# A change to a kernel

A Trainium2 kernel in raw Bass. Each change is traced through the code before it is run; then its result is given, and at the end why.

## The inputs

From the reference program:

~~~python
kernel_name = 'mk_flamingo_gated_d1_seqx_r4_c4e83a'
~~~

The reference program's inputs, by name, type and shape:

~~~text
x: float32 [8, 512, 256]
ctx_1024: float32 [8, 512, 256]
g_xattn: float32 [1]
g_ffn: float32 [1]
L0_xattn_Wq: float32 [256, 256]
L0_xattn_Wk: float32 [256, 256]
L0_xattn_Wv: float32 [256, 256]
L0_xattn_Wo: float32 [256, 256]
L0_ffn_Wg: float32 [256, 8]
L0_ffn_bg: float32 [8]
L0_ffn_W1: float32 [8, 256, 256]
L0_ffn_b1: float32 [8, 256]
L0_ffn_W2: float32 [8, 256, 256]
L0_ffn_b2: float32 [8, 256]
~~~

## The kernel

This version passes the check below. Parts that the changes do not touch are left out, as marked.

~~~python
from contextlib import ExitStack
import concourse.bass as bass
from concourse import mybir
ALU = mybir.AluOpType
ACT = mybir.ActivationFunctionType
AX = mybir.AxisListType
F32 = mybir.dt.float32
BF16 = mybir.dt.bfloat16
I32 = mybir.dt.int32
U32 = mybir.dt.uint32
P = 128
D = 256
KC = D // P
H = 16
EPS = 1e-5
GB = 4
T8 = 8
T_DVE = 2
E = 8
DE = D + E
RING = 8
ROW = D + 4
C_ID, C_TRI, C_MASK, C_REV, C_BASE, C_TRI8 = 0, P, 2 * P, 2 * P + 8, 2 * P + 16, 2 * P + 24
C_TOK = C_TRI8 + 64
C_NUM = C_TOK + 32
C_BLK = C_NUM + E * 32
C_END = C_BLK + 2
def wait(eng, sem, value):
    if isinstance(value, int) and value <= 0:
        return
    eng.wait_ge(sem, value)
def wait_apart(eng, sem, value, passed):
    if isinstance(value, int) and value <= 0:
        return
    eng.wait_ge(sem, value)
    eng.sem_inc(passed, 1)
class Steps:
    def __init__(self, eng, sem, call, per_call):
        self.eng, self.sem, self.base, self.per, self.at = eng, sem, call * per_call, per_call, 0
    def then(self, ins, passed=None):
        ins.then_inc(self.sem, 1)
        self.at += 1
        assert self.at <= self.per
        if passed is None:
            self.eng.wait_ge(self.sem, self.base + self.at)
        else:
            wait_apart(self.eng, self.sem, self.base + self.at, passed)
def flamingo_block(nc, x, x_t, ctx_t, g_x, g_f, w_kv, w_qg, w_o, wo_t, bg, w1b, w2, b2, consts, out):
# ... lines 49 to 57 left out
    rows = nc.dram_tensor("routed_rows", (E * region, ROW), F32).ap()
    with ExitStack() as stack:
        def sb(name, shape, dt=F32):
            return stack.enter_context(nc.sbuf_tensor("sb_" + name, shape, dt))
        def ps(name, shape):
            return stack.enter_context(nc.psum_tensor("ps_" + name, shape, F32))
        def sem(name):
            return stack.enter_context(nc.semaphore(name))
# ... lines 66 to 190 left out
        def slots(eng, pre, slot):
            pre()
            slot(0, 0)
            slot(1, 1)
            with eng.Fori(1, pairs // 2 - 1) as turn:
                slot(2 * turn, 0)
                slot(2 * turn + 1, 1)
            for k in range(pairs - 2, pairs):
                slot(k, k % 2)
        def has(k, shift):
            return not isinstance(k, int) or 0 <= k + shift < pairs
        def block_slots(eng, slot, skew):
            with eng.Fori(1, blocks // RING) as turn:
                for q in range(RING):
                    slot(RING * turn + q, q, turn)
            for b in range(blocks - blocks % RING, blocks + skew):
                slot(b, b % RING, b // RING)
        def divide(eng, n, s):
            if s == 0:
                eng.wait_ge(rt_done, n + 1)
                wait(eng, ot_done, n)
            ins = eng.tensor_tensor(cn[:, s], om[:, s, :, 0:H],
                                    rt[:, s, 0:H].unsqueeze(1).broadcast_to([P, H, H]), ALU.mult)
            if s == 1:
                ins.then_inc(cn_done, 1)
        def fetch_w1(eng, b, q):
            ex = eng.value_load(tab[0:1, 1, bass.ds(b, 1)], min_val=0, max_val=E - 1)
            wait(eng, gelu_done, b - RING + 1)
            eng.dma_start(w1_sb[q][:], w1b[bass.ds(ex, 1)].rearrange("a p f -> p (a f)")).then_inc(w1_in[q], 16)
        def act_fetches(b, q):
            return q % 2 == 1 and not (isinstance(b, int) and b < RING)
        @block.sync
        def _(sp):
            def load_x(n):
                sp.wait_ge(x_in, 16 * n)
                sp.dma_start(x_sb[:, bass.ds(2 * n, 2), :], x_v[:, bass.ds(2 * n, 2), :]).then_inc(x_in, 16)
            def load(n):
                if has(n, 1):
                    load_x(n + 1)
                sp.wait_ge(v_done, n)
                sp.dma_start(ct[:].rearrange("p a b c -> p (a b c)"),
                             ctx_t[bass.ds(n, 1)].rearrange("a p f -> p (a f)")).then_inc(ct_in, 16)
                sp.wait_ge(q_done, n)
                sp.dma_start(xt[:].rearrange("p a b c -> p (a b c)"),
                             x_t[bass.ds(n, 1)].rearrange("a p f -> p (a f)")).then_inc(xt_in, 16)
# ... lines 236 to 258 left out
            def fetch(b, q, turn):
                row = sp.value_load(tab[0:1, 0, bass.ds(b, 1)], min_val=0, max_val=(E - 1) * region + tokens)
                wait(sp, yf_done, b - RING + 1)
                sp.dma_start(xb[q][:], rows[bass.ds(row, P), :]).then_inc(xb_in[q], 16)
                if not act_fetches(b, q):
                    fetch_w1(sp, b, q)
# ... lines 265 to 275 left out
        def _(pe):
            def project(src, w, dst, width, done):
                for s in range(2):
                    for kc in range(KC):
                        last = pe.matmul(dst[:, s * 512:s * 512 + width] if width > D else dst[:, s * D:(s + 1) * D],
                                         lhsT=src[:, kc, s, :], rhs=w[:, kc, :],
                                         start=(kc == 0), stop=(kc == KC - 1))
                    if done is wo_done:
                        last.then_inc(done, 1)
                if done is not wo_done:
                    last.then_inc(done, 1)
            def pr_read(n, out_sem):
                if isinstance(n, int) and n < 3:
                    wait(pe, out_sem, n)
                else:
                    pe.wait_ge(res_step, 4 * (n - 3) + 2)
            def project_k(n):
                pe.wait_ge(ct_in, 16 * (n + 1))
                pr_read(n, yk_out)
                project(ct, wkv[:, 0], pr[:, 512:1024], D, k_done)
            def project_v(n):
                pr_read(n, yv_out)
                project(ct, wkv[:, 1], pr[:, 0:512], D, v_done)
            def project_q(n):
                pe.wait_ge(xt_in, 16 * (n + 1))
                wait(pe, qn_done, n)
                wait(pe, yq_out, n)
                wait(pe, rank_read, n - 2)
                project(xt, wqg_c, qg, DE, q_done)
            def transpose_y(y, bank, done):
                for g in range(GB):
                    last = pe.transpose(tr[bank][:, g * P:(g + 1) * P],
                                        y[:, T8 * g:T8 * (g + 1), :].rearrange("p t h -> p (t h)"), ident)
                last.then_inc(done, 1)
            def transpose_k(n):
                pe.wait_ge(yk_out, n + 1)
                wait(pe, qt_out, n)
                transpose_y(y_k, 0, kt_done)
            def transpose_v(n):
                pe.wait_ge(yv_out, n + 1)
                wait(pe, vt_out, n)
                wait(pe, ot_out, n - 1)
                transpose_y(y_v, 1, vt_done)
            def transpose_q(n):
                pe.wait_ge(yq_out, n + 1)
                pe.wait_ge(kt_out, n + 1)
                wait(pe, at_out, 2 * n - 1)
                transpose_y(y_q, 0, qt_done)
# ... lines 324 to 338 left out
            def transpose_a(n, s, more):
                pe.wait_ge(exp_done, 2 * n + s + 1)
                if more:
                    pe.wait_ge((kt_out, vt_out)[s], n + 2)
                elif s == 1:
                    pe.wait_ge(ot_out, n)
                for g in range(GB):
                    last = pe.transpose(tr[s][:, g * P:(g + 1) * P],
                                        pe_x[:, s, g * P:(g + 1) * P], ident)
                last.then_inc(at_done, 1)
            def values(n, s):
                pe.wait_ge(vb_done, n + 1)
                pe.wait_ge(at_out, 2 * n + s + 1)
                for g in range(GB):
                    for c in range(4):
                        i = (g * 4 + c) * 2 + s
                        q = s * 512 + g * P
                        last = pe.matmul(so[32 * c:32 * c + H, q:q + P], lhsT=at[:, s, g, c, :],
                                         rhs=vb[:, i, :, :].rearrange("p t h -> p (t h)"),
                                         start=True, stop=True)
                last.then_inc(av_done, 1)
            def transpose_o(n, bank):
                pe.wait_ge(cn_done, n + 1)
                for kc in range(KC):
                    for s in range(2):
                        q = (kc * 2 + s) * P
                        last = pe.transpose(bank[:, q:q + P],
                                            cn[:, s, 8 * kc:8 * kc + 8, :].rearrange("p h i -> p (h i)"), ident)
                last.then_inc(ot_done, 1)
            def project_o(n, more):
                pe.wait_ge(ot_out, n + 1)
                if more:
                    pe.wait_ge(yv_out, n + 3)
                    pe.wait_ge(yk_out, n + 3)
                project(ot, wog, pr, DE, wo_done)
            def ranks(n):
                pe.wait_ge(oh_done, n + 1)
                rhs = oh_b[:].rearrange("p s e -> p (s e)")
                pe.matmul(rank_ps[:, 0:2 * E], lhsT=tri[:], rhs=rhs, start=True, stop=True)
                pe.matmul(rank_ps[:, 2 * E:4 * E], lhsT=ones[:], rhs=rhs, start=True, stop=True).then_inc(rank_done, 1)
# ... lines 379 to 435 left out
            def transpose_b(b, i):
                pe.wait_ge(xbn_done, b + 1)
                wait(pe, xbt_out, b - 1)
                for kc in range(KC):
                    last = pe.transpose(tr[i][:, kc * P:(kc + 1) * P], xbn[i][:, kc * P:(kc + 1) * P], ident)
                last.then_inc(xbt_done, 1)
# ... lines 442 to 454 left out
            def layer2(b, i):
                ex = pe.value_load(tab[0:1, 1, bass.ds(b, 1)], min_val=0, max_val=E - 1)
                pe.wait_ge(gelu_done, b + 1)
                wait(pe, yb_done, b - 1)
                if isinstance(b, int) and b < 2:
                    pe.wait_ge(res_step, 4 * last_pair + b + 1)
                for ic in range(KC):
                    last = pe.matmul(pr[:, 512 * i:512 * i + D], lhsT=ht[i][:, ic, :],
                                     rhs=w2_sb[:, bass.ds(ex, 1), ic, :].rearrange("p a d -> p (a d)"),
                                     start=(ic == 0), stop=(ic == KC - 1))
                last.then_inc(y_done, 1)
            def expert_slot(b, q, turn):
                i = q % 2
                known = isinstance(b, int)
                if not known or b < blocks:
                    layer1(b, q, turn)
                if not known or b > 0:
                    layer2(b - 1, 1 - i)
                if not known or b + 2 < blocks:
                    transpose_b(b + 2, i)
# ... lines 475 to 483 left out
            for b in range(1, RING):
# ... lines 485 to 489 left out
                else:
                    expert_slot(b, b, 0)
                if b == RING - 2:
                    pe.wait_ge(lap_done, 1)
                    pe.matmul(qg[:, 0:32], lhsT=ones[:], rhs=lap_d[:], start=True, stop=True).then_inc(lap_spread, 1)
            block_slots(pe, expert_slot, 1)
        @block.scalar
        def _(act):
            def scale_q(n):
                act.wait_ge(q_done, n + 1)
                act.wait_ge(ln_pow, n + 1)
                wait(act, yq_out, n)
                for s in range(2):
                    last = act.activation(q_n[:, s, :], qg[:, 512 * s:512 * s + D], ACT.Copy, scale=rstd[:, s:s + 1])
                last.then_inc(qn_done, 1)
            def copy_qt(n):
                act.wait_ge(qt_done, n + 1)
                wait(act, score_done, 2 * n)
                act.copy(qt[:].rearrange("p a b -> p (a b)"), tr[0][:]).then_inc(qt_out, 1)
            def copy_kt(n):
                act.wait_ge(kt_done, n + 1)
                wait(act, kb_done, 2 * n)
                act.copy(kt[:].rearrange("p a b -> p (a b)"), tr[0][:]).then_inc(kt_out, 1)
            def copy_vt(n):
                act.wait_ge(vt_done, n + 1)
                wait(act, vb_done, n)
                act.copy(vt[:].rearrange("p a b -> p (a b)"), tr[1][:]).then_inc(vt_out, 1)
            def spread(dst, src, first, end):
                for t in range(first, end):
                    last = act.activation(dst[:, :, t, :], src[:], ACT.Copy, scale=cst[:, C_MASK + t:C_MASK + t + 1])
                return last
            def spread_k(n, first, end):
                if first == T_DVE:
                    wait(act, score_done, 2 * n)
                    act.wait_ge(kt_out, n + 1)
                last = spread(kb, kt, first, end)
                if end == T8:
                    last.then_inc(kb_done, 1)
            def spread_v(n, first, end):
                if first == 0:
                    wait(act, av_done, 2 * n)
                    act.wait_ge(vt_out, n + 1)
                last = spread(vb, vt, first, end)
                if end == T8:
                    last.then_inc(vb_done, 1)
            def exps(n, s):
                act.wait_ge(sub_done, 2 * n + s + 1)
                act.activation(pe_x[:, s, :], pe_x[:, s, :], ACT.Exp, scale=float(H) ** -0.5).then_inc(exp_done, 1)
            def copy_at(n, s):
                act.wait_ge(at_done, 2 * n + s + 1)
                wait(act, av_done, 2 * n)
                act.copy(at[:, s].rearrange("p g c i -> p (g c) i"),
                         tr[s][:].rearrange("p (q w) -> p q w", w=32)[:, :, 0:H]).then_inc(at_out, 1)
            def copy_ot(n, bank):
                act.wait_ge(ot_done, n + 1)
                wait(act, wo_done, 2 * n)
                act.copy(ot[:].rearrange("p a b c -> p (a b c)"), bank).then_inc(ot_out, 1)
# ... lines 547 to 577 left out
            def pre():
                copy_kt(0)
                spread_k(0, T_DVE, 5)
                scale_q(0)
                spread_k(0, 5, T8)
                copy_vt(0)
                copy_qt(0)
                act.wait_ge(gate_in, 48)
                act.activation(tg[:], gates[:], ACT.Tanh).then_inc(tanh_ok, 1)
            slots(act, pre, slot)
            def expert_slot(b, q, turn):
                i = q % 2
                known = isinstance(b, int)
                if not known or b < blocks:
                    gelu(b, q)
                if not known or b + 2 < blocks:
                    copy_xbt(b + 2, i)
                ahead = 3
                if (not known or b + ahead < blocks) and act_fetches(b + ahead, (q + ahead) % RING):
                    fetch_w1(act, b + ahead, (q + ahead) % RING)
            def gelu(b, q):
                i = q % 2
                act.wait_ge(h_done, b + 1)
                wait(act, y_done, b - 1)
                for ic in range(KC):
                    last = act.activation(ht[i][:, ic, :], so[:, 512 * i + ic * P:512 * i + (ic + 1) * P], ACT.Gelu,
                                          bias=w1_sb[q][:, KC * D + ic:KC * D + ic + 1])
                last.then_inc(gelu_done, 1)
            def copy_xbt(b, i):
                act.wait_ge(xbt_done, b + 1)
                wait(act, h_done, b - 1)
                act.copy(xbt[i][:].rearrange("p a b -> p (a b)"), tr[i][:, 0:KC * P]).then_inc(xbt_out, 1)
# ... lines 610 to 615 left out
            for b in range(1, RING):
                if b == RING - 2:
                    act.wait_ge(tab_done, 2)
                expert_slot(b, b, 0)
            block_slots(act, expert_slot, 0)
        @block.vector
        def _(dve):
            def stats_x_1(n):
                dve.wait_ge(x_in, 16 * (n + 1))
                for s in range(2):
                    last = dve.bn_stats(st[:, s, :], x_sb[:, bass.ds(2 * n + s, 1), :].rearrange("p a d -> p (a d)"))
                last.then_inc(ln_step, 1)
            def stats_x_2(n):
                wait_apart(dve, ln_step, 2 * n + 1, passed_dve)
                for s in range(2):
                    last = dve.bn_aggr(mv[:, s, :], st[:, s, :])
                last.then_inc(ln_step, 1)
            def stats_x_3(n):
                dve.wait_ge(ln_step, 2 * n + 2)
                wait(dve, ln_pow, n)
                dve.tensor_scalar(ve[:], mv[:, :, 1], EPS, None, ALU.add).then_inc(ln_var, 1)
            def turn_k(n):
                dve.wait_ge(k_done, n + 1)
                wait(dve, kt_done, n)
                dve.transpose(y_k[:].rearrange("p t h -> p h t"),
                              pr[:, 512:1024].rearrange("p (s h i) -> p h s i", s=2, h=H)).then_inc(yk_out, 1)
            def turn_v(n):
                dve.wait_ge(v_done, n + 1)
                wait(dve, vt_done, n)
                dve.transpose(y_v[:].rearrange("p t j -> p j t"),
                              pr[:, 0:512].rearrange("p (s h j) -> p j s h", s=2, h=H)).then_inc(yv_out, 1)
            def turn_q(n):
                dve.wait_ge(qn_done, n + 1)
                dve.tensor_copy(xg[:, bass.ds(n, 1)].rearrange("p a s e -> p (a s) e"),
                                qg[:].rearrange("p (s c) -> p s c", s=2)[:, :, D:DE])
                wait(dve, qt_done, n)
                dve.transpose(y_q[:].rearrange("p t h -> p h t"),
                              q_n[:].rearrange("p s (h i) -> p h s i", h=H)).then_inc(yq_out, 1)
            def spread_k(n):
                dve.wait_ge(kt_out, n + 1)
                wait(dve, score_done, 2 * n)
                for t in range(T_DVE):
                    last = dve.tensor_scalar(kb[:, :, t, :], kt[:], cst[:, C_MASK + t:C_MASK + t + 1], None, ALU.mult)
                last.then_inc(kb_done, 1)
            def scores_of(s):
                return so[:, 512 * s:512 * (s + 1)].rearrange("p (t j) -> p t j", j=H)
            def largest(n, s):
                dve.wait_ge(score_done, 2 * n + s + 1)
                dve.tensor_reduce(mx[:, s, :], scores_of(s), AX.X, ALU.max).then_inc(max_done, 1)
            def shift(n, s):
                wait(dve, at_done, 2 * n)
                dve.wait_ge(max_done, 2 * n + s + 1)
                dve.tensor_tensor(pe_x[:, s, :].rearrange("p (t j) -> p t j", j=H), scores_of(s),
                                  mx[:, s, :].unsqueeze(2).broadcast_to([P, 32, H]), ALU.subtract).then_inc(sub_done, 1)
            def sums(n, s):
                dve.wait_ge(exp_done, 2 * n + s + 1)
                dve.tensor_reduce(sm[:, s, :], pe_x[:, s, :].rearrange("p (t j) -> p t j", j=H), AX.X, ALU.add).then_inc(sum_done, 1)
            def invert(n):
                dve.wait_ge(sum_done, 2 * n + 2)
                wait(dve, rt_done, n)
                dve.reciprocal(rs[:], sm[:]).then_inc(inv_done, 1)
            def turn_inverse(n):
                dve.wait_ge(inv_done, n + 1)
                wait(dve, cn_done, n)
                dve.transpose(rt[:].rearrange("p s t -> p (s t)"), rs[:].rearrange("p s t -> p (s t)")).then_inc(rt_done, 1)
            def turn_o(n, s):
                wait(dve, cn_done, n)
                dve.wait_ge(av_done, 2 * n + s + 1)
                dve.transpose(om[:, s], so[:, 512 * s:512 * (s + 1)].rearrange("p (t h) -> p h t", h=H)).then_inc(om_done, 1)
# ... lines 685 to 700 left out
            def wide(ap):
                return ap.unsqueeze(1).broadcast_to([P, 2, E])
            def deep(ap):
                return ap.unsqueeze(2).broadcast_to([P, 2, E])
            def pick_1(n, xs):
                dve.wait_ge(res_pow, n + 1)
                for s in range(2):
                    last = dve.scalar_tensor_tensor(lg[:, s, :], lg[:, s, :], xs[:, s, D + 1:D + 2],
                                                    bg_sb[:], ALU.mult, ALU.add)
                last.then_inc(pick_step, 1)
            def pick_2(n):
                dve.wait_ge(pick_step, 4 * n + 1)
                dve.tensor_reduce(lm[:], lg[:], AX.X, ALU.max).then_inc(pick_step, 1)
            def pick_3(n):
                dve.wait_ge(pick_step, 4 * n + 2)
                for s in range(2):
                    last = dve.scalar_tensor_tensor(le[:, s, :], lg[:, s, :], lm[:, s:s + 1], cst[:, C_REV:C_REV + E],
                                                    ALU.is_equal, ALU.mult)
                last.then_inc(pick_step, 1)
            def pick_4(n):
                dve.wait_ge(pick_step, 4 * n + 3)
                dve.tensor_reduce(lw[:], le[:], AX.X, ALU.max).then_inc(pick_step, 1)
            def pick_5(n):
                dve.wait_ge(pick_step, 4 * n + 4)
                wait(dve, rank_done, n)
                dve.tensor_tensor(oh[:], le[:], deep(lw[:]), ALU.is_equal)
                dve.tensor_tensor(oh_b[:], le[:], deep(lw[:]), ALU.is_equal).then_inc(oh_done, 1)
            def read_ranks(n):
                dve.wait_ge(rank_done, n + 1)
                dve.tensor_copy(tot[:].rearrange("p s e -> p (s e)"), rank_ps[:, 2 * E:4 * E])
                dve.tensor_tensor(rb[:], rank_ps[:, 0:2 * E].rearrange("p (s e) -> p s e", s=2), wide(base[:]),
                                  ALU.add).then_inc(rank_read, 1)
            def place_1(n):
                dve.wait_ge(rank_read, n + 1)
                dve.tensor_tensor(rb[:, 1, :], rb[:, 1, :], tot[:, 0, :], ALU.add)
                dve.tensor_tensor(base[:], base[:], tot[:, 0, :], ALU.add).then_inc(pos_step, 1)
            def place_2(n):
                dve.wait_ge(pos_step, 3 * n + 1)
                dve.tensor_tensor(rb[:], rb[:], oh[:], ALU.mult)
                dve.tensor_tensor(base[:], base[:], tot[:, 1, :], ALU.add).then_inc(pos_step, 1)
            def place_3(n):
                dve.wait_ge(pos_step, 3 * n + 2)
                dve.tensor_reduce(pos[:], rb[:], AX.X, ALU.add).then_inc(pos_step, 1)
            def place_4(n):
                dve.wait_ge(pos_step, 3 * n + 3)
                wait(dve, routed, 32 * n)
                dve.tensor_copy(pos_i[:], pos[:]).then_inc(pos_done, 1)
            b_num, b_rows = cst[:, C_BLK:C_BLK + 1], cst[:, C_BLK + 1:C_BLK + 2]
            def tab_wait(which, step):
                dve.wait_ge(tab_step, 8 * which + step)
            def tab_1(which, pairs_placed):
                dve.wait_ge(pos_step, 3 * pairs_placed - 1)
                dve.tensor_scalar(fin[:], base[:], -float(P), None, ALU.add)
                dve.scalar_tensor_tensor(nbm[:], base[:].unsqueeze(2).broadcast_to([P, E, 32]), (1.0 - P, 0.0)[which],
                                         cst[:, C_NUM:C_NUM + E * 32].rearrange("p (e m) -> p e m", e=E),
                                         ALU.add, ALU.is_gt).then_inc(tab_step, 1)
            def tab_2(which):
                tab_wait(which, 1)
                dve.tensor_reduce(nb[:], nbm[:], AX.X, ALU.add).then_inc(tab_step, 1)
            def tab_2b():
                tab_wait(1, 2)
                dve.tensor_tensor(nb[:], nb[:], taken[:], ALU.subtract).then_inc(left_done, 1)
                dve.wait_ge(left_done, 1)
            def tab_3(which):
                tab_wait(which, 2)
                dve.scalar_tensor_tensor(org[:], nb[:], float(P), start[:] if which else cst[:, C_BASE:C_BASE + E],
                                         ALU.mult, ALU.add)
                dve.tensor_tensor(cmm[:], nb[:].unsqueeze(1).broadcast_to([P, E, E]),
                                  cst[:, C_TRI8:C_TRI8 + 64].rearrange("p (a b) -> p a b", a=E), ALU.mult).then_inc(tab_step, 1)
            def tab_4(which):
                tab_wait(which, 3)
                dve.tensor_reduce(cum[:, 0, :], cmm[:], AX.X, ALU.add).then_inc(tab_step, 1)
            def tab_5(which):
                tab_wait(which, 4)
                dve.tensor_scalar(past[:], cum[:, 0, :], b_num, None, ALU.is_le)
                dve.scalar_tensor_tensor(org[:], cum[:, 0, :], -float(P), org[:], ALU.mult, ALU.add)
                dve.tensor_tensor(cum[:, 1, :], cum[:, 0, :], nb[:], ALU.subtract).then_inc(tab_step, 1)
            def tab_6(which):
                tab_wait(which, 5)
                dve.tensor_tensor(slack[:], org[:], fin[:], ALU.subtract)
                dve.tensor_reduce(tab_f[:, 1, 0:1], past[:], AX.X, ALU.add)
                dve.scalar_tensor_tensor(at_row[:], org[:], b_rows, fin[:], ALU.add, ALU.min)
                dve.scalar_tensor_tensor(mine[:], cum[:, 1, :], b_num, past[:], ALU.is_le, ALU.subtract).then_inc(tab_step, 1)
            def tab_7(which):
                tab_wait(which, 6)
                dve.tensor_scalar(tab_f[:, 1, 0:1], tab_f[:, 1, 0:1], float(E - 1), None, ALU.min)
                dve.tensor_tensor(at_row[:], at_row[:], mine[:], ALU.mult).then_inc(tab_step, 1)
            def tab_8(which):
                tab_wait(which, 7)
                dve.tensor_reduce(tab_f[:, 0, 0:1], at_row[:], AX.X, ALU.add).then_inc(tab_step, 1)
            def tab_9(which):
                tab_wait(which, 8)
                dve.transpose(tab_t[:].rearrange("p a b -> p (a b)"),
                              tab_f[:].rearrange("p a b -> p (a b)")).then_inc(turned, 1)
            def tab_10(which):
                dve.wait_ge(turned, which + 1)
                first, count = ((0, RING), (RING, 32))[which]
                dve.tensor_copy(tab[:, :, first:first + count], tab_t[:, :, 0:count]).then_inc(tab_done, 1)
            def taken_1():
                tab_wait(0, 5)
                dve.tensor_scalar(cum_e[:], cum[:], float(RING), None, ALU.min).then_inc(taken_step, 1)
            def taken_2():
                dve.wait_ge(taken_step, 1)
                dve.tensor_tensor(taken[:], cum_e[:, 0, :], cum_e[:, 1, :], ALU.subtract).then_inc(taken_step, 1)
            def taken_3():
                dve.wait_ge(taken_step, 2)
                dve.scalar_tensor_tensor(start[:], taken[:], float(P), cst[:, C_BASE:C_BASE + E],
                                         ALU.mult, ALU.add).then_inc(taken_step, 1)
            def lap_1():
                dve.wait_ge(tab_done, 2)
                dve.scalar_tensor_tensor(past[:], slack[:], b_rows, mine[:], ALU.add, ALU.mult).then_inc(lap_step, 1)
            def lap_2():
                dve.wait_ge(lap_step, 1)
                dve.tensor_reduce(lap[:], past[:], AX.X, ALU.add).then_inc(lap_step, 1)
            def lap_3():
                dve.wait_ge(lap_step, 2)
                dve.tensor_scalar(lap_d[:], cst[:, C_ID:C_ID + 32], lap[:], None, ALU.mult).then_inc(lap_done, 1)
            def lap_4():
                dve.wait_ge(lap_spread, 1)
                dve.tensor_scalar(skip[:, RING:RING + 32], qg[:, 0:32], b_num, 2.0 * tokens, ALU.is_gt, ALU.mult).then_inc(lap_step, 1)
            def norm_b(b, q, turn):
                i = q % 2
                dve.wait_ge(xb_in[q], 16 * (turn + 1))
                wait(dve, xbt_done, b - 1)
                dve.tensor_scalar(xbn[i][:], xb[q][:, 0:D], xb[q][:, D:D + 1], xb[q][:, D + 1:D + 2],
                                  ALU.subtract, ALU.mult).then_inc(xbn_done, 1)
            def finish(b, q, nth):
                i = q % 2
                ex = dve.value_load(tab[0:1, 1, bass.ds(b, 1)], min_val=0, max_val=E - 1)
                dve.wait_ge(y_done, b + 1)
                wait(dve, stored[i], 16 * nth)
                dve.tensor_tensor(yo[i][:], pr[:, 512 * i:512 * i + D],
                                  b2_sb[:, bass.ds(ex, 1), :].rearrange("p a d -> p (a d)"), ALU.add).then_inc(yb_done, 1)
                dve.tensor_tensor(tok_i[i][:], xb[q][:, D + 2:D + 3], skip[:, bass.ds(b, 1)], ALU.add)
                dve.wait_ge(yb_done, b + 1)
                dve.scalar_tensor_tensor(yf[i][:], yo[i][:], tg[:, 1:2], xb[q][:, 0:D], ALU.mult, ALU.add).then_inc(yf_done, 1)
            def slot(k, q):
                tab_now = isinstance(k, int) and k == last_pair - 1
                if has(k, 1):
                    stats_x_1(k + 1)
                if has(k, -2):
                    pick_4(k - 2)
                if has(k, 0):
                    largest(k, 0)
                if has(k, -2):
                    pick_5(k - 2)
                if has(k, 1):
                    stats_x_2(k + 1)
                if has(k, 0):
                    shift(k, 0)
                    largest(k, 1)
                if has(k, 1):
                    stats_x_3(k + 1)
                    turn_k(k + 1)
                if has(k, 0):
                    shift(k, 1)
                if has(k, -2):
                    read_ranks(k - 2)
                    place_1(k - 2)
                    place_2(k - 2)
                if has(k, 0):
                    sums(k, 0)
                if tab_now:
                    tab_1(0, k - 1)
                if has(k, -2):
                    place_3(k - 2)
                if has(k, 1):
                    turn_v(k + 1)
                if tab_now:
                    tab_2(0)
                if has(k, -2):
                    place_4(k - 2)
                if has(k, 0):
                    sums(k, 1)
                if tab_now:
                    tab_3(0)
                if has(k, 0):
                    invert(k)
                if tab_now:
                    tab_4(0)
                if has(k, 1):
                    turn_q(k + 1)
                if tab_now:
                    tab_5(0)
                if has(k, 0):
                    turn_inverse(k)
                if tab_now:
                    tab_6(0)
                if has(k, 1):
                    spread_k(k + 1)
                if tab_now:
                    tab_7(0)
                if has(k, -1):
                    residual(k - 1, xs[1 - q])
                if tab_now:
                    tab_8(0)
                if isinstance(k, int) and k == last_pair:
                    norm_b(0, 0, 0)
                    norm_b(1, 1, 0)
                if has(k, 0):
                    turn_o(k, 0)
                if tab_now:
                    tab_9(0)
                if has(k, -1):
                    pick_1(k - 1, xs[1 - q])
                if has(k, 0):
                    turn_o(k, 1)
                if tab_now:
                    tab_10(0)
                if isinstance(k, int) and k == last_pair:
                    dve.wait_ge(om_done, 2 * pairs)
                    divide(dve, k, 0)
                    divide(dve, k, 1)
                if has(k, -1):
                    pick_2(k - 1)
                if tab_now:
                    taken_1()
                if has(k, -1):
                    pick_3(k - 1)
                if tab_now:
                    taken_2()
                    taken_3()
            def pre():
                step = Steps(dve, setup_step, 0, 3)
                dve.memset(neg_half[:], -0.5)
                dve.memset(ones[:], 1.0)
                dve.memset(mean_w[:], 1.0 / D)
                for i in range(2):
                    dve.memset(xs[i][:], 0.0)
                dve.memset(tab_f[:], 0.0)
                dve.memset(skip[:], 0.0)
                dve.memset(pad_row[:], 0.0)
                step.then(dve.memset(so[:], 0.0))
                dve.memset(pad_row[:, D + 2:D + 3], 2.0 * tokens)
                dve.sem_inc(zero_ok, 1)
                turn_k(0)
                dve.wait_ge(wq_in, 16)
                dve.wait_ge(mean_done, 1)
                dve.tensor_tensor(wqg_c[:], wqg[:], qg[:, 0:DE].unsqueeze(1).broadcast_to([P, KC, DE]),
                                  ALU.subtract).then_inc(wqg_ok, 1)
                stats_x_1(0)
                stats_x_2(0)
                stats_x_3(0)
                turn_v(0)
                dve.wait_ge(cst_in, 16)
                spread_k(0)
                turn_q(0)
                dve.tensor_copy(tri[:], cst[:, C_TRI:C_TRI + P])
                step.then(dve.tensor_copy(base[:], cst[:, C_BASE:C_BASE + E]))
                dve.sem_inc(consts_ok, 1)
                dve.wait_ge(wo_in, 32)
                dve.wait_ge(wog_done, 1)
                dve.tensor_copy(wog[:, :, D:DE], pr[:, 0:KC * E].rearrange("p (c e) -> p c e", c=KC)).then_inc(wog_ok, 1)
                dve.wait_ge(gate_in, 48)
                dve.wait_ge(tanh_ok, 1)
            slots(dve, pre, slot)
            def expert_slot(b, q, turn):
                known = isinstance(b, int)
                if not known or b + 3 < blocks:
                    norm_b(b + 3, (q + 3) % RING, turn + (q + 3) // RING)
                if not known or b > 0:
                    finish(b - 1, (q - 1) % RING, RING // 2 * turn + (q - 1) // 2)
            dve.wait_ge(late_in, 32)
            n = last_pair - 1
            pick_4(n)
            norm_b(2, 2, 0)
            pick_5(n)
            norm_b(3, 3, 0)
            read_ranks(n)
            place_1(n)
            place_2(n)
            place_3(n)
            place_4(n)
            n = last_pair
            residual(n, xs[n % 2])
            expert_slot(1, 1, 0)
            pick_1(n, xs[n % 2])
            pick_2(n)
            pick_3(n)
            pick_4(n)
            pick_5(n)
            expert_slot(2, 2, 0)
            read_ranks(n)
            place_1(n)
            place_2(n)
            tab_1(1, pairs)
            place_3(n)
            tab_2(1)
            place_4(n)
            tab_2b()
            tab_3(1)
            norm_b(6, 6, 0)
            tab_4(1)
            finish(2, 2, 1)
            tab_5(1)
            tab_6(1)
            tab_7(1)
            tab_8(1)
            tab_9(1)
            tab_10(1)
            expert_slot(4, 4, 0)
            lap_1()
            lap_2()
            lap_3()
            for b in range(5, RING):
                finish(b - 1, b - 1, (b - 1) // 2)
                if b == RING - 1:
                    lap_4()
                norm_b(b + 3, (b + 3) % RING, 1)
            dve.wait_ge(lap_step, 3)
            block_slots(dve, expert_slot, 1)
        @block.gpsimd
        def _(pool):
            def pow_x(n):
                pool.wait_ge(ln_var, n + 1)
                wait(pool, qn_done, n)
                pool.tensor_tensor(rstd[:], ve[:], neg_half[:], ALU.pow).then_inc(ln_pow, 1)
            def pow_x1(n, xs):
                pool.wait_ge(res_var, n + 1)
                pool.tensor_tensor(xs[:, :, D + 1], ve1[:], neg_half[:], ALU.pow).then_inc(res_pow, 1)
            def route(n, xs):
                pool.wait_ge(pos_done, n + 1)
                wait_apart(pool, res_pow, n + 1, passed_pool)
                for s in range(2):
                    pool.indirect_dma_start(rows, bass.IndirectOffsetOnAxis(ap=pos_i[:, s:s + 1], axis=0),
                                            xs[:, s, :], None).then_inc(routed, 16)
            def slot(k, q):
                if has(k, -1) and has(k, 0):
                    pool.wait_ge(om_done, 2 * k)
                    divide(pool, k - 1, 0)
                    divide(pool, k - 1, 1)
                if has(k, 1):
                    pow_x(k + 1)
                if has(k, -2):
                    route(k - 2, xs[q])
                if has(k, -1):
                    pow_x1(k - 1, xs[1 - q])
            def pre():
                pool.wait_ge(zero_ok, 1)
                pow_x(0)
            slots(pool, pre, slot)
            def store(b, q, turn):
                i = q % 2
                wait_apart(pool, yf_done, b + 1, passed_pool)
                pool.indirect_dma_start(out, bass.IndirectOffsetOnAxis(ap=tok_i[i][:, 0:1], axis=0),
                                        yf[i][:], None, bounds_check=tokens - 1, oob_is_err=False).then_inc(stored[i], 16)
            route(last_pair - 1, xs[(last_pair - 1) % 2])
            pow_x1(last_pair, xs[last_pair % 2])
            for b in range(RING):
                store(b, b, 0)
                if b == 1:
                    route(last_pair, xs[last_pair % 2])
            block_slots(pool, store, 0)
def kernel(x, ctx_1024, g_xattn, g_ffn, L0_xattn_Wq, L0_xattn_Wk, L0_xattn_Wv, L0_xattn_Wo, L0_ffn_Wg,
           L0_ffn_bg, L0_ffn_W1, L0_ffn_b1, L0_ffn_W2, L0_ffn_b2):
    import concourse.bacc as bacc
    import numpy as np
    from concourse.bass_utils import run_bass_kernel_spmd
    a = {k: np.asarray(v) for k, v in locals().items() if k in (
        "x", "ctx_1024", "g_xattn", "g_ffn", "L0_xattn_Wq", "L0_xattn_Wk", "L0_xattn_Wv", "L0_xattn_Wo",
        "L0_ffn_Wg", "L0_ffn_bg", "L0_ffn_W1", "L0_ffn_b1", "L0_ffn_W2", "L0_ffn_b2")}
    shape = a["x"].shape
    tokens = shape[0] * shape[1]
    tiles = tokens // P
    pairs = tiles // 2
    region = P + tokens
    def chunked(w):
        return np.moveaxis(w.reshape(w.shape[:-2] + (KC, P, w.shape[-1])), -3, -2)
    ctx_t = a["ctx_1024"].reshape(P, pairs, 2, KC, P).transpose(1, 4, 3, 2, 0).reshape(pairs, P, KC * 2 * P)
    x_t = a["x"].reshape(P, pairs, 2, KC, P).transpose(1, 4, 3, 2, 0).reshape(pairs, P, KC * 2 * P)
    w_kv = np.stack([chunked(a[f"L0_xattn_W{n}"].T) for n in "kv"], axis=1)
    w_qg = chunked(np.concatenate([a["L0_xattn_Wq"].T, a["L0_ffn_Wg"]], axis=1))
    w1 = chunked(a["L0_ffn_W1"]).reshape(E, P, KC * D)
    b1 = a["L0_ffn_b1"].reshape(E, KC, P).transpose(0, 2, 1)
    w1b = np.concatenate([w1, b1], axis=2)
    w2 = chunked(a["L0_ffn_W2"]).transpose(1, 0, 2, 3)
    p = np.arange(P)
    consts = np.zeros((P, C_END), np.float32)
    consts[:, C_ID:C_ID + P] = np.eye(P)
    consts[:, C_TRI:C_TRI + P] = p[:, None] < p[None, :]
    consts[:, C_MASK:C_MASK + T8] = (p[:, None] // H) == np.arange(T8)[None, :]
    consts[:, C_REV:C_REV + E] = E - np.arange(E)
    consts[:, C_BASE:C_BASE + E] = region * np.arange(E) + P
    consts[:, C_TRI8:C_TRI8 + E * E] = (np.arange(E)[None, :] <= np.arange(E)[:, None]).reshape(-1)
    consts[:, C_TOK:C_TOK + tiles] = tiles * p[:, None] + np.arange(tiles)[None, :]
    consts[:, C_NUM:C_NUM + E * 32] = (region * np.arange(E)[:, None] + P + P * np.arange(32)[None, :]).reshape(-1)
    consts[:, C_BLK:C_BLK + 2] = np.stack([p, P * p], axis=1)
    ins = {
        "x_in": a["x"].reshape(tokens, D), "xt_in_": x_t, "ctx_in": ctx_t, "gx_in": a["g_xattn"], "gf_in": a["g_ffn"],
        "wkv_in": w_kv, "wqg_in": w_qg, "wo_in_": chunked(a["L0_xattn_Wo"]),
        "wot_in": chunked(a["L0_xattn_Wo"].T), "bg_in": a["L0_ffn_bg"], "w1_in_": w1b,
        "w2_in": w2, "b2_in": a["L0_ffn_b2"].reshape(-1), "consts_in": consts,
    }
    ins = {k: np.ascontiguousarray(v) for k, v in ins.items()}
    nc = bacc.Bacc("TRN2", target_bir_lowering=False, num_devices=1)
    aps = [nc.dram_tensor(k, v.shape, mybir.dt.from_np(v.dtype), kind="ExternalInput").ap() for k, v in ins.items()]
    out = nc.dram_tensor("out_rows", (tokens, D), F32, kind="ExternalOutput").ap()
    flamingo_block(nc, *aps, out)
    r = run_bass_kernel_spmd(nc, [ins], core_ids=[0])
    return r.results[0]["out_rows"].reshape(shape)
~~~

## The check

Each version is built for the chip and then run in the instruction-level simulator with its race detector on. The run must end, and the outputs must be finite and agree with the reference within bounds. A version can fail by a data race, a semaphore race, a deadlock, NaN or inf, wrong values, a read of memory that it has not written, or a refusal by the build. The simulator fills memory that was never written with NaN and refuses most reads of bytes that still belong to an earlier tile.

## Change 1, to the kernel above

~~~diff
--- before.py
+++ after.py
@@ -992,13 +992,14 @@
             norm_b(6, 6, 0)
             tab_4(1)
             finish(2, 2, 1)
+            norm_b(7, 7, 0)
             tab_5(1)
             tab_6(1)
             tab_7(1)
             tab_8(1)
             tab_9(1)
             tab_10(1)
-            expert_slot(4, 4, 0)
+            finish(3, 3, 1)
             lap_1()
             lap_2()
             lap_3()
~~~

### Trace

1. The diff, by hunk order.
 - Added after `finish(2, 2, 1)`: `norm_b(7, 7, 0)` on the vector queue. It reads xb[7], writes xbn[1], waits xb_in[7] and xbt_done, and increments xbn_done.
 - `expert_slot(4, 4, 0)` becomes `finish(3, 3, 1)`. This touches yo[1], tok_i[1], yf[1], PSUM pr[:, 512:768], and y_done, stored[1], yb_done and yf_done.

2. Is any work lost or doubled? The vector `expert_slot(4, 4, 0)` expands to `norm_b(b + 3, (q + 3) % RING, turn + (q + 3) // RING)` = norm_b(7, 7, 0), because 7 // 8 = 0. It then gives `finish(b - 1, ...)` = finish(3, 3, 4*0 + 3//2) = finish(3, 3, 1). Both calls survive with the same arguments. Only norm_b(7) moves, to a place ahead of tab_5(1).

3. Order of norms on the queue: 0 and 1 in slot last_pair, then 2, 3, 4 (expert_slot(1)), 5 (expert_slot(2)), 6, now 7. The loop then gives 8, 9, 10. `pe.wait_ge(xbn_done, b + 1)` therefore still counts blocks in order: the value 8 is reached by norm_b(7).

4. Can norm_b(7) stall for ever in the earlier place? It waits `xbt_done` >= 6, which means transpose_b(0..5). transpose_b(5) is the tail of the PE slot 3: `layer1(3)`, `layer2(2)`, `transpose_b(5)`. The finish(2) just before waits `y_done, b + 1` = 3, which is layer2(2) in that same slot. So PE is already past layer1(3) and layer2(2) when finish(2) has passed its wait.

5. What remains for transpose_b(5)? `xbn_done` >= 6 comes from norm_b(5), which was issued in expert_slot(2). `wait(pe, xbt_out, b - 1)` needs 4, which is copy_xbt(3) in ACT slot 1. layer2(2) waited on `gelu_done` 3, and gelu(2) sits in ACT slot 2, behind copy_xbt(3) on the ACT queue. Neither wait needs tab_5 or anything later. PE lines 475 to 489 are partly left out, so whether b = 3 takes the else branch is not visible. The visible late wait, `pe.wait_ge(lap_done, 1)`, comes only after slot 6.

6. The other wait is `xb_in[q], 16 * (turn + 1)` = 16 on xb_in[7]. fetch(7) on SP has `wait(sp, yf_done, b - RING + 1)` = 0, which emits nothing. Its row comes from tab column 7, and tab_10(0) writes columns 0..7. So the second table is not a data need. norm_b(6) already stood before tab_4(1), so fetch(6) does not wait for tab_done 2. The SP call sequence (265 to 275) is left out; a tab_done wait placed between fetch(6) and fetch(7) would hang here, but no printed line shows one. `act_fetches` returns false for int b < RING, so ACT's `tab_done` wait at b = 6 does not gate it.

7. Is xbn[1] overwritten too early? Its last reader is transpose_b(5), and xbt_done >= 6 is the completion count of that transpose. xb[7] is written by fetch(7), whose completion is the full 16. The next write, fetch(15), waits yf_done >= 8, which is behind finish(7). norm_b(9), the next writer of xbn[1], waits xbt_done 8, so transpose_b(7) has read it.

8. Vector neighbours. tab_5(1) keeps `tab_wait(which, 4)`, and its operands past, cum, org and nb are disjoint from xb and xbn. tab_step keeps the same increments in the same order: values 9..16 for the second table.

9. finish(3) now directly follows tab_10(1). Does its `value_load(tab[0:1, 1, bass.ds(b, 1)]...)` at column 3 collide with the unawaited write? tab_10(1) writes `tab[:, :, first:first + count]`, columns 8..39. Column 3 is outside them. skip column 3 was set to zero in pre, while lap_4 writes 8..39.

10. finish(3) waits: y_done >= 4 is layer2(3) in PE slot 4, which asks for yb_done 2 (finish(1), past). stored[1] >= 16 is store(1), behind yf_done 2. It also shows yf from finish(1) was complete, so reuse of yo[1], yf[1] and tok_i[1] is covered. store(3) comes only after yf_done 4, so no other increment can meet that stored[1] wait.

11. Downstream: lap_1 still waits `tab_done, 2`; norm_b(8) waits xbt_done 7, which is transpose_b(6), fed by norm_b(6). The PE slot 5 gets xbn_done 8 sooner than before, and transpose_b(7) still waits xbt_out 6 before writing tr[1].

12. Weighing: the riskiest move is norm_b(7)'s wait ahead of tab_5(1). `dve.wait_ge(y_done, b + 1)` in finish(2) together with `wait(dve, xbt_done, b - 1)` closes both the order and the overwrite. The unseen SP sequence leaves a small doubt about a hang. The forecast is a pass.

Verdict before the run: it passes the check (chance of passing: 90 in 100).

### Result

The version passed the check.

## Why change 1 passed

A near version deadlocked:

~~~text
DeadlockException: Deadlock detected!
simulate(): machine quiescent with 5 timeline(s) still parked — deadlock:
  Core 0: SP waits for DVE, DVE waits for SP.
  The program has branches, so an instruction said to be still to come may never run.
  Core 0: SP is stuck at I-343 (EventSemaphore, just after kernel.py:219): tab_done (Sem165) is 1 and must be >= 2. DVE I-4135 (TensorCopy, kernel.py:798) would add 1, but comes 13 instructions after I-4116, where DVE is stuck.
  Core 0: DVE is stuck at I-4116 (EventSemaphore, just before kernel.py:825): xb_in7 (Sem179) is 16 and must be >= 32. SP I-614 (DMACopy, kernel.py:262) would add 16, but comes 81 instructions after I-343, where SP is stuck.
[cut]
~~~

From that version to this one:

~~~diff
--- before.py
+++ after.py
@@ -993,5 +993,5 @@
             tab_4(1)
             finish(2, 2, 1)
-            norm_b(7, 7, 1)
+            norm_b(7, 7, 0)
             tab_5(1)
             tab_6(1)
~~~

The delicate place is the wait inside the moved call: `dve.wait_ge(xb_in[q], 16 * (turn + 1))`. With `norm_b(7, 7, 0)` it asks for 16 on xb_in[7], which the first-lap fetch of block 7 supplies. That is the same turn the removed call carried, since `turn + (q + 3) // RING` is 0 + 7 // 8 = 0.

The near version passed turn 1, so the vector engine wanted 32. Its message shows xb_in7 at 16: the first fetch had landed. The missing 16 belongs to a further DMA on SP, which comes 81 instructions after I-343, where SP waits for tab_done 2. The vector instruction that would add that increment, I-4135, comes 13 instructions after the stuck I-4116, since `norm_b` now stands before `tab_10(1)`. Each engine waits for the other.

With turn 0 the loop does not form: at that point the message has tab_done at 1 and xb_in7 already at 16. The other wait, `wait(dve, xbt_done, b - 1)`, asks for 6 and is fed by transpose_b(5), whose inputs are issued earlier. `finish(3, 3, 1)` is the other half of the removed `expert_slot(4, 4, 0)`, with equal arguments.

On a chip. No chip run of this version is shown, and a pass in the simulator leaves that open.

The trace in hindsight. The forecast was right. Steps 2 and 6 decided it: step 2 recounts the turn as 0, and step 6 sets the wait at 16 and finds block 7 in the first table's columns 0..7. Step 6 left one doubt open, a tab_done wait between fetch(6) and fetch(7) in the left-out SP sequence; the pass closes it, and the near message agrees, with xb_in7 at 16 while tab_done is 1. Step 5 also leaned on left-out PE lines for slot 3; the pass shows that nothing hung there in the simulator.

To carry over. When a software-pipelined call is unrolled by hand and moved ahead of the step that releases the next lap, recompute its turn argument, and check that the semaphore value it asks for is reached by fetches that do not need that later step.
